# A change to a kernel

A Trainium2 kernel in raw Bass. Each change is traced through the code before it is run; then its result is given, and at the end why.

## The inputs

From the reference program:

~~~python
kernel_name = 'mk_flamingo_gated_d1_seqx_r2_4c112f'
~~~

The reference program's inputs, by name, type and shape:

~~~text
x: float32 [8, 224, 512]
ctx_1024: float32 [8, 750, 512]
g_xattn: float32 [1]
g_ffn: float32 [1]
L0_xattn_Wq: float32 [512, 512]
L0_xattn_Wk: float32 [512, 512]
L0_xattn_Wv: float32 [512, 512]
L0_xattn_Wo: float32 [512, 512]
L0_xattn_bo: float32 [512]
L0_ffn_gate_w: float32 [8, 512]
L0_ffn_gate_b: float32 [8]
L0_ffn_rms_w: float32 [8]
L0_ffn_w1: float32 [8, 512, 1024]
L0_ffn_b1: float32 [8, 1024]
L0_ffn_w2: float32 [8, 1024, 512]
L0_ffn_b2: float32 [8, 512]
~~~

## The kernel

This version passes the check below. Parts that the changes do not touch are left out, as marked.

~~~python
from contextlib import ExitStack
import concourse.bass as bass
from concourse import mybir
ALU = mybir.AluOpType
ACT = mybir.ActivationFunctionType
F32 = mybir.dt.float32
F32R = mybir.dt.float32r
AX = mybir.AxisListType
P = 128
B, NQ, D = 8, 224, 512
NK = 750
H, DH = 8, 64
G = 4
KC = D // P
QT = NQ // 2
KT = NK // 6
NKT = NK // KT
SCORES = slice(512 - 376, 512 - 376 + NK)
HALVES = [(0, 376), (376, NK)]
# ... lines 20 to 28 left out
TH = PT * P // 2
# ... lines 30 to 32 left out
BLOCKS = [(0, 0), (1, 1), (1, 0), (0, 1)]
# ... lines 34 to 47 left out
def number(item, b):
    kind, db = item[0], item[1]
    n = b + db
    if kind == "B":
        return item[2] + 1
    if kind == "C":
        return n * KC + (item[2] * 2 + item[3] + 1)
    if kind in "OY":
        return n * 2 + (item[2] + 1)
    if kind == "X":
        return n + 1
    if kind == "J":
        return item[2] + 1
    if kind == "K":
        return n * 8 + (item[2] * 4 + item[4] * 2 + item[3] + 1)
# ... lines 63 to 69 stand in the diff
        return n * 16 + (item[2] * 2 + item[3] + 1)
    assert kind in "PD"
    return n * 8 + (item[2] + 1)
SCALER = ("act", "pool")
LATE_HEAD = 4
BANKED = "KQVTOYPBHJ"
RING = 4
Y_BANKS = (3, 0)
def plan(text):
    items = []
    for word in text.split():
        db = {"<": -1, ">": 1}.get(word[1:2], 0)
        items.append((word[0], db, *(int(n) for n in word[1 + abs(db):].split(".") if n)))
# ... lines 83 to 97 stand in the diff
    """),
# ... lines 99 to 122 stand in the diff
        D<7 M1.1 L<1.0 L<1.1 M2.1 D1 M3.1 C>0.0 C>0.1 L>0.0 M4.1 L>0.1 D3 M5.1 C>1.0 M6.1 C>1.1 M7.1 D5 M>0.1
    """),
# ... lines 125 to 145 stand in the diff
    "pool": plan("""
        D<7 M1.1 L<1.0 L<1.1 F M2.1 M3.1 D1 G0 W0.0 G1 W0.1 W0.2 G2 D3 W0.3 Z W0.4 D5 G3 W1.0 D7 W1.1 W1.2 W1.3
# ... lines 148 to 154 stand in the diff
    return "act" if isinstance(b, int) and b == B - 1 and item[2] >= LATE_HEAD else SCALER[item[3]]
def banks(plan, before):
    def in_turn(items):
        items = [i for i in items if i[0] in BANKED]
        return [((n - len(items)) % RING, i) for n, i in enumerate(items)]
    last = {bank: item for bank, item in in_turn(before)}
    out = {}
    for bank, item in in_turn(plan):
        out[item] = (bank, last.get(bank))
        last[bank] = item
# ... lines 165 to 167 left out
def alone(eng, waits_passed):
    eng.sem_inc(waits_passed, 1)
def flamingo_kernel(nc, x, xt, ctx, g_xattn, g_ffn, Wq, Wk, Wv, Wo, bo, gate_w, gate_b, rms_w, w1, b1, w2, b2, out,
                    x2_scratch, xt_scratch):
    FIRST = {eng: [i for i in items if i[1] >= 0] for eng, items in BODY_PLAN.items()}
    bank_of = {
# ... lines 174 to 176 left out
        "last": banks(END_PLAN["pe"], shifted(BODY_PLAN["pe"], -1)),
    }
    out_rows = out.rearrange("b q d -> (b q) d")
    with ExitStack() as st:
        def sem(name):
            return st.enter_context(nc.semaphore(name))
        def alloc(stack, name, shape, dt=F32):
            return stack.enter_context(nc.sbuf_tensor(name, shape, dt))
        ident = alloc(st, "ident", [P, P])
        tanh_g = alloc(st, "tanh_g", [P, 2])
# ... lines 187 to 192 stand in the diff
        ps_scores = [st.enter_context(nc.psum_tensor(f"scores{i}", [P, 1024], F32)) for i in range(2)]
        with ExitStack() as att:
            def a(name, shape, dt=F32):
                return alloc(att, name, shape, dt)
            wk = a("wk", [P, 2, KC, D], F32R)
# ... lines 198 to 204 stand in the diff
            ctx_raw = a("ctx_raw", [P, KC, HK])
            xnT = [a("xnT_hi", [P, KC, NQ], F32R), None]
            with ExitStack() as staging:
                x_turned = alloc(staging, "x_turned", [P, KC, NQ])
            xnT[1] = a("xnT_lo", [P, KC, NQ], F32R)
            with ExitStack() as staging:
# ... lines 211 to 217 stand in the diff
                w_raw = alloc(staging, "w_raw", [P, len(WEIGHT_PIECES), KC, GW])
            probs = a("probs", [P, 4, NK])
            probsT = a("probsT", [P, 2, 3, 2 * NQ], F32R)
            att_tmp = a("att_tmp", [P, NQ])
            att_sum = a("att_sum", [P, NQ])
            attT = a("attT", [P, 2, H // 2, NQ], F32R)
            xres = a("xres", [P, 2, D])
            yT = a("yT", [P, 2, KC, QT])
            xa = a("xa", [P, 2, D])
# ... lines 227 to 261 left out
        in_psum = {k: sem(f"{k}_in_psum") for k in "KQVTOYSPBJ"}
        hi_out = {k: sem(f"{k}_hi_out") for k in "CXKQVTYP"}
        lo_out = {k: sem(f"{k}_lo_out") for k in "CXKQVTOYPBJ"}
# ... lines 265 to 267 left out
        w_loaded = [sem(f"w_loaded{i}") for i in range(len(WEIGHT_PIECES))]
# ... lines 269 to 299 left out
        passed = {k: sem(f"{k}_waits_passed") for k in ("sp", "act", "dve", "pool")}
# ... lines 301 to 306 left out
        def x_source(i):
# ... lines 308 to 310 left out
            kc, half = {"P1": (0, 0), "P2": (2, 0), "P3": (2, 1), "P5": (0, 1)}[name]
# ... lines 312 to 336 left out
        def steps(eng, run, begin=(0, 0, 0)):
            for p in range(NP):
                for j in range(JS):
                    if (p, 0, j) >= begin:
                        run((p, 0, j))
                with eng.Fori(1, NE - 1) as e:
                    for j in range(JS):
# ... lines 344 to 356 stand in the diff
                k0, k1 = HALVES[half]
                for pair in range(2):
                    if isinstance(b, int) and b == 0:
                        dst = ctx_head if half else ctx_raw
                    else:
                        sp.wait_ge(lo_out["C"], b * KC + (half * 2 + pair - 1))
                        alone(sp, passed["sp"])
                        dst = ctx_raw
                    c = slice(2 * pair, 2 * pair + 2)
                    sp.dma_start(dst[:, c, 0:k1 - k0], ctx[b, :, c, k0:k1]).then_inc(ctx_loaded[half][pair], 16)
# ... lines 367 to 373 left out
            def load_xt(b):
                if not (isinstance(b, int) and b == 0):
                    sp.wait_ge(in_psum["Q"], number(("Q", -1, 1, 1), b))
# ... lines 377 to 380 left out
            def store_x2(b, qt):
                sp.wait_ge(lo_out["O"], number(("O", 0, qt), b))
                alone(sp, passed["sp"])
                sp.dma_start(x2_scratch[b, qt * QT:(qt + 1) * QT, :], xres[0:QT, qt, :]).then_inc(x2_stored[qt], 16)
            def store_yT(b, qt):
                sp.wait_ge(lo_out["Y"], number(("Y", 0, qt), b))
# ... lines 387 to 433 left out
            def load_first():
                sp.wait_ge(in_psum["K"], number(("K", 0, 1, 1, 1), B - 1))
                for qt in range(2):
                    sp.wait_ge(yT_stored[qt], 16 * (B // NP))
                load_x_raw(0)
# ... lines 439 to 446 stand in the diff
                if name == "first":
                    sp.wait_ge(pool_w_lo, len(POOL_PIECES))
                    for qt in range(2):
                        load_xres(b, qt)
                else:
                    store_x2(b - 1, 0)
                    store_x2(b - 1, 1)
                    load_xres_next(b)
                for qt in range(2):
                    if name != "first":
                        store_yT(b - 1, qt)
                    if name == "last" and qt == 0:
                        load_first()
                    if name != "last":
                        if name != "first":
                            sp.wait_ge(in_psum["Y"], number(("Y", -1, qt), b))
                        else:
                            sp.wait_ge(ln_var, n_ln(0, 0, qt))
                        alone(sp, passed["sp"])
                        load_x(b + 1, qt)
                if name != "last":
                    load_ctx(b + 1, 1)
                    load_xt(b + 1)
            batches(sp, batch)
            sp.wait_ge(in_psum["Q"], number(("Q", 0, 1, 1), B - 1))
# ... lines 472 to 517 left out
        def _(pe):
            def three(bank, parts, first=True, last=True):
                n, total = 0, 3 * len(parts)
                for s, m in parts:
                    for i, j in ((0, 0), (0, 1), (1, 0)):
                        mm = pe.matmul(bank, s[i], m[j], start=first and n == 0, stop=last and n == total - 1)
                        n += 1
                return mm
            def transposes(bank, tile, rows, cols):
                for c in range(KC):
# ... lines 528 to 534 stand in the diff
                if kind != "H":
                    n = number(item, b)
                if kind in BANKED:
                    i, before = bank_table[item]
                    bank = ps[i]
                    if before is not None and before[0] == "H":
                        name = MIX[before[2]]
                        if name == "P1":
                            pe.wait_ge(p1_out, 1)
                        else:
                            pe.wait_ge(sum_out, SUMS.index(LAST_SUM[name]) + 1)
                    elif before is not None:
                        pe.wait_ge(lo_out[before[0]], number(before, b))
                if kind == "H":
                    return product((0, 0, 0), item[2])
                db = item[1]
                if kind == "Y":
                    pe.wait_ge(ln_out, n_out(b + db, item[2]))
                    last = transposes(bank, xa[:, item[2], :], QT, P)
                elif kind == "J":
                    pe.wait_ge(wq_summed, item[2] + 1)
                    last = pe.matmul(bank[:, 0:GW], mean_of[:, :], yT[:, item[2]].rearrange("p c k -> p (c k)")[:, 0:GW], start=True, stop=True)
                elif kind == "K":
                    _, _, g, p, half = item
                    k0, k1 = HALVES[half]
                    cols = slice((2 * g + p) * P, (2 * g + p + 1) * P)
                    keys = slice(k0, k1)
                    for c in range(KC):
                        pe.wait_ge(lo_out["C"], number(("C", db, half, c // 2), b))
                        last = three(bank[:, 0:k1 - k0], [([wk[:, s, c, cols] for s in range(2)],
                                                           [ctxT[:, s, c, keys] for s in range(2)])],
                                     first=c == 0, last=c == KC - 1)
                elif kind == "Q":
                    _, _, g, p = item
                    pe.wait_ge(lo_out["X"], number(("X", db), b))
                    cols = slice((2 * g + p) * P, (2 * g + p + 1) * P)
# ... lines 571 to 582 stand in the diff
                    pe.wait_ge(lo_out["K"], number(("K", db, g, hh // 2, 1), b))
                    pe.wait_ge(lo_out["Q"], number(("Q", db, g, hh // 2), b))
                    if not (isinstance(b, int) and n <= 2):
                        pe.wait_ge(exp_out, n - 2)
                    rows = slice(qt * QT, (qt + 1) * QT)
                    for k0, k1 in HALVES:
                        for s in range(2):
                            last = pe.matmul(ps_scores[qt][0:QT, SCORES.start + k0:SCORES.start + k1],
                                             qst[g][:, s, hh, rows], kst[g][:, hh, k0:k1], start=s == 0, stop=s == 1)
                elif kind == "T":
                    _, _, h, k = item
                    if k == 0:
                        for qt in range(2):
                            pe.wait_ge(probs_scaled[qt], (b + db) * H + (h + 1))
                    for kt in range(2 * k, 2 * k + 2):
                        for qt in range(2):
                            at = (kt % 2) * NQ + qt * QT
                            last = pe.transpose(bank[0:KT, at:at + QT],
                                                probs[0:QT, (h % 2) * 2 + qt, kt * KT:(kt + 1) * KT],
                                                ident[0:QT, 0:QT])
                elif kind == "P":
# ... lines 604 to 614 stand in the diff
                                             start=kt == 0 and s == 0, stop=kt == NKT - 1 and s == 1)
                elif kind == "O":
                    qt = item[2]
                    pe.wait_ge(att_lo, (b + db + 1) * (H // 2))
                    rows = slice(qt * QT, (qt + 1) * QT)
                    last = three(bank[0:QT, :], [([attT[:, s, c, rows] for s in range(2)],
                                                  [wo[:, s, c, :] for s in range(2)]) for c in range(KC)])
                elif kind == "B":
                    pe.wait_ge(b2_loaded, 16)
                    pe.wait_ge(small_set, 1)
                    last = pe.matmul(bank[:, :], ones8, b2_rows, start=True, stop=True)
                last.then_inc(in_psum[kind], 1)
            def product(g, i):
# ... lines 628 to 640 left out
                if last_reader and not early(g, 1 - last_reader[0]):
                    pe.wait_ge(sum_out, upto(NS, g, NS * last_reader[0] + SUMS.index(last_reader[1]) + 1))
# ... lines 643 to 651 left out
            def second(g, t):
# ... lines 653 to 658 left out
                if early(g, 1) and t < RING:
                    if t == 0:
                        pe.wait_ge(lo_out["B"], 1)
                        pe.wait_ge(lo_out["P"], B * H)
                        pe.wait_ge(lo_out["O"], B * 2)
                        pe.wait_ge(sum_out, NS)
                else:
                    if at(g, (0, 0, 1)) and t < 2:
                        pe.wait_ge(lo_out["Y"], B * 2 - 1 + t)
                    pe.wait_ge(y_added, upto(NM, g, t - 3))
                bank = ps[(3 * j + t) % RING]
# ... lines 670 to 676 left out
            def last_y(qt):
                pe.wait_ge(ln_out, n_out(B - 1, qt))
                pe.wait_ge(y_added, qt + 4)
                transposes(ps[Y_BANKS[qt]], xa[:, qt, :], QT, P).then_inc(in_psum["Y"], 1)
            pe.wait_ge(consts_set, 4)
            def weights_split(n):
                pool_n = sum(1 for k in POOL_PIECES if k < n)
                if n > pool_n:
                    pe.wait_ge(w_lo, n - pool_n)
                if pool_n:
# ... lines 687 to 707 stand in the diff
                    if part == 0:
                        pe.wait_ge(gate_split, 2)
                        if p:
# ... lines 711 to 713 left out
                    terms = [("P1", 0), ("P2", 2)] if part == 0 else [("P1", 0), ("P5", 0), ("P3", 2)]
# ... lines 715 to 748 left out
        def _(dve):
            def split_w(i):
# ... lines 751 to 753 left out
                cols = slice(g * GW, (g + 1) * GW)
# ... lines 755 to 766 left out
            def lnorm_apply(which, b, src, dst, slot):
                dve.wait_ge(ln_rstd, n_ln(which, b, slot % 2))
                dve.tensor_scalar(dst, src, mean_var[0:QT, slot, 0:1], rstd[0:QT, slot:slot + 1],
# ... lines 770 to 776 stand in the diff
                if kind == "L":
                    which, qt = item[2:]
                    if which == 0:
                        dve.wait_ge(x_loaded[qt], (b + db) * 16 + 16)
                        return lnorm_stats(0, b + db, xa[0:QT, qt, :], qt)
                    dve.wait_ge(lo_out["O"], number(("O", db, qt), b))
                    return lnorm_stats(1, b + db, xres[0:QT, qt, :], 2 + qt)
                if kind == "A":
                    which, qt = item[2:]
                    return lnorm_apply(which, b + db, xres[0:QT, qt, :], xa[0:QT, qt, :], 2 * which + qt)
# ... lines 787 to 794 left out
                if kind == "J":
                    i = WEIGHT_PIECES.index(("wq", item[2]))
                    dve.wait_ge(in_psum["J"], item[2] + 1)
                    mean = ps[bank_table[item][0]][:, 0:GW]
                    dve.tensor_tensor(w_raw[:, i], w_raw[:, i], mean.unsqueeze(1).to_broadcast([P, KC, GW]),
                                      ALU.subtract).then_inc(lo_out["J"], 1)
                    return
                if kind == "X":
                    dve.wait_ge(hi_out["X"], number(item, b))
                    sub(xnT[1][:, :, :], x_turned[:, :, :], xnT[0][:, :, :]).then_inc(lo_out["X"], 1)
# ... lines 805 to 811 left out
                if kind == "C":
                    if db:
                        return
                    _, _, half, pair = item
# ... lines 816 to 819 left out
                    sub(ctxT[:, 1, c, k0:k1], src[:, c, 0:k1 - k0], ctxT[:, 0, c, k0:k1]).then_inc(lo_out["C"], 1)
# ... lines 821 to 827 left out
                if kind == "B":
                    dve.wait_ge(in_psum["B"], 1)
                    dve.tensor_copy(b2_sum[:, :], ps[bank_table[item][0]][:, :]).then_inc(lo_out["B"], 1)
                    return
                bank = ps[bank_table[item][0]]
                n = number(item, b)
                dve.wait_ge(hi_out[kind], n)
                if kind == "K":
                    _, _, g, p, half = item
                    keys = slice(*HALVES[half])
                    n = keys.stop - keys.start
                    sub(kst[g][64:128, 2 * p, keys], bank[0:64, 0:n], kst[g][0:64, 2 * p, keys])
                    last = sub(kst[g][0:64, 2 * p + 1, keys], bank[64:128, 0:n], kst[g][64:128, 2 * p + 1, keys])
                elif kind == "Q":
                    _, _, g, p = item
                    for odd in range(2):
                        src = slice(64 * odd, 64 * odd + 64)
                        for to in range(2):
                            last = dve.scalar_tensor_tensor(
# ... lines 847 to 856 stand in the diff
                last.then_inc(lo_out[kind], 1)
            def special(item, b, bank_table):
                kind, db = item[0], item[1]
                if kind == "S":
                    _, _, h, qt = item[:4]
                    i = (h % 2) * 2 + qt
                    n = number(item, b)
                    dve.wait_ge(in_psum["S"], n)
                    if h == 0:
                        dve.wait_ge(ln_rstd, n_ln(0, b + db, qt))
# ... lines 867 to 869 left out
                    if h == 0:
                        dve.wait_ge(q_scale_set, (b + db) * 2 + (qt + 1))
# ... lines 872 to 874 left out
                elif kind == "R":
                    _, _, h, qt = item[:4]
# ... lines 877 to 879 left out
                elif kind == "M":
                    _, _, h, qt = item
# ... lines 882 to 886 left out
                elif kind == "D":
                    h = item[2]
                    n = number(item, b)
                    bank = ps[bank_table[("P", db, h)][0]] if ("P", db, h) in bank_table else ps[RING - 1]
                    rows = slice(64 * (h % 2), 64 * (h % 2) + 64)
                    dve.wait_ge(hi_out["P"], n)
                    if h % 2 == 0 and not (isinstance(b, int) and n == 1):
                        dve.wait_ge(att_lo, (b + db) * (H // 2) + h // 2)
                    last = dve.tensor_tensor(att_sum[rows, :], bank[rows, 0:NQ], att_tmp[rows, :], ALU.add)
                    last.then_inc(lo_out["P"], 1)
                elif kind == "O":
                    qt = item[2]
                    n = number(item, b)
                    dve.wait_ge(in_psum["O"], n)
                    dve.wait_ge(xres_biased, n)
                    dve.scalar_tensor_tensor(xres[0:QT, qt, :], ps[bank_table[item][0]][0:QT, :], tanh_g[0:QT, 0:1],
# ... lines 903 to 909 stand in the diff
            def split_x(p, i):
                dve.wait_ge(x_hi, p * NM + i + 1)
                sub(xs[:, i, 1], x_source(i), xs[:, i, 0]).then_inc(x_split, 1)
            def h_sums(g, name):
                product, other, q, after = {"U2": ("P6", 4, 3, None), "C11": ("P2", 4, 0, None),
                                            "U3": ("P7", 3, 2, None), "C22": ("P5", 2, 1, "U3"),
                                            "V": ("P5", 3, 3, "U3"), "C21": ("P4", 2, 2, "C22"),
                                            "C12": ("P3", 3, 3, "V")}[name]
                dve.wait_ge(mix_psum, upto(NM, g, MIX.index(product) + 1))
                if name == "U3" and at(g, (0, 0, 0)):
                    after = "U2"
                if after:
                    dve.wait_ge(sum_out, upto(NS, g, SUMS.index(after) + 1))
# ... lines 923 to 930 left out
            def h_low(g, q):
                ht, half = BLOCKS[q]
                cols = slice(half * TH, (half + 1) * TH)
                dve.wait_ge(h_act, upto(4, g, q + 1))
                sub(hs[g[2] % 2][:, 1, ht, cols], h_full[:, q, :], hs[g[2] % 2][:, 0, ht, cols]).then_inc(h_split, 1)
            def add_up(g, t):
                p, e, j = g
                first = isinstance(e, int) and (e, j) == (0, 0)
# ... lines 939 to 960 left out
            def tiles(g, before):
                for t in range(PT):
                    if before:
                        add_up(before, t)
                    if t < 2 and g:
                        h_low(g, t + 2)
                    if at(before or g, (0, NE - 1, JS - 2)) and t in (2, 4, 6):
# ... lines 968 to 976 stand in the diff
                chained[0] += 1
                dve.wait_ge(gate_step, chained[0])
            chained = [0]
# ... lines 980 to 1010 left out
            def split_gate():
# ... lines 1012 to 1015 left out
                sub(gate_st[:, :, NE:2 * NE], gate_raw[:, :, :], gate_st[:, :, 0:NE]).then_inc(gate_split, 1)
# ... lines 1017 to 1033 left out
            for t in range(NM):
                add_up((NP - 1, NE - 1, JS - 1), t)
                result(1, t)
        @block.scalar
# ... lines 1038 to 1044 stand in the diff
                    i = (h % 2) * 2 + qt
                    act.wait_ge(inv_out, number(item, b))
                    alone(act, passed["act"])
                    copy(probs[0:QT, i, :], probs[0:QT, i, :],
# ... lines 1049 to 1052 left out
                if kind == "N":
                    name, g = WEIGHT_PIECES[item[2]]
                    if item[2] not in POOL_PIECES:
                        w = {"wk": wk, "wq": wq, "wv": wv}[name]
                        if name == "wq":
                            act.wait_ge(lo_out["J"], g + 1)
                        else:
                            act.wait_ge(w_loaded[item[2]], 16)
                        copy(w[:, 0, :, g * GW:(g + 1) * GW], w_raw[:, item[2]]).then_inc(w_hi, 1)
                    return
                if kind == "C":
                    _, _, half, pair = item
# ... lines 1065 to 1069 left out
                    act.wait_ge(ctx_loaded[half][pair], 16)
                    copy(ctxT[:, 0, c, k0:k1], src[:, c, 0:k1 - k0]).then_inc(hi_out["C"], 1)
# ... lines 1072 to 1077 left out
                if kind == "X":
                    act.wait_ge(xt_loaded, n * 16)
                    copy(xnT[0][:, :, :], x_turned[:, :, :]).then_inc(hi_out["X"], 1)
                    return
                if kind == "S":
                    _, _, h, qt = item[:4]
                    i = (h % 2) * 2 + qt
                    act.wait_ge(max_out, n)
                    if not (isinstance(b, int) and n <= 4):
                        act.wait_ge(in_psum["T"], number(("T", db, h, 2), b) - 6)
# ... lines 1088 to 1091 left out
                if kind == "P":
                    here, there = (0, 64) if item[2] % 2 == 0 else (64, 0)
                    act.wait_ge(in_psum["P"], n)
                    if not (isinstance(b, int) and n <= 2):
                        act.wait_ge(lo_out["P"], n - 2)
                    copy(att_tmp[here:here + 64, :],
                         ps[bank_table[item][0]][there:there + 64, 0:NQ]).then_inc(hi_out["P"], 1)
                    return
                bank = ps[bank_table[item][0]]
                act.wait_ge(in_psum[kind], n)
                if kind == "Y":
                    if not (isinstance(b, int) and b + db == 0):
                        act.wait_ge(yT_stored[item[2]], (b + db) * 16)
                    copy(yT[:, item[2]], bank[:, 0:KC * QT].rearrange("p (c k) -> p c k", c=KC)).then_inc(lo_out["Y"], 1)
                    return
                elif kind == "K":
                    _, _, g, p, half = item
                    keys = slice(*HALVES[half])
                    n = keys.stop - keys.start
                    copy(kst[g][0:64, 2 * p, keys], bank[0:64, 0:n])
                    last = copy(kst[g][64:128, 2 * p + 1, keys], bank[64:128, 0:n])
                elif kind == "Q":
                    _, _, g, p = item
                    for odd in range(2):
                        for to in range(2):
# ... lines 1117 to 1125 stand in the diff
                last.then_inc(hi_out[kind], 1)
            def round_x(p, i):
                if MIX[i] in X_MIXED:
                    act.wait_ge(x_mixed, p * 4 + X_MIXED.index(MIX[i]) + 1)
# ... lines 1130 to 1136 stand in the diff
                    act.wait_ge(mix_psum, upto(NM, (0, NE - 1, JS - 1), i + 1))
                copy(xs[:, i, 0], x_source(i)).then_inc(x_hi, 1)
            def keep_p1(g):
                act.wait_ge(mix_psum, upto(NM, g, 1))
                if not early(g, 1):
                    act.wait_ge(sum_out, upto(NS, g, SUMS.index("C11") + 1 - NS))
                    alone(act, passed["act"])
                copy(h_sum[:, 4, :], product_bank(g, "P1")[:, 0:TH]).then_inc(p1_out, 1)
            def gelu(g, q):
                p, e, j = g
                ht, half = BLOCKS[q]
                if at(g, (0, 0, 0)) and q == 0:
                    act.wait_ge(b1_loaded, 16)
                act.wait_ge(sum_out, upto(NS, g, SUMS.index(("C11", "C22", "C21", "C12")[q]) + 1))
                src = h_sum[:, q, :]
                if at(g, (0, 0, 0)) and q == 0:
                    act.wait_ge(in_psum["S"], number(("S", 0, H - 1, 1), B - 1))
# ... lines 1154 to 1160 left out
                act.activation(hs[j % 2][:, 0, ht, half * TH:(half + 1) * TH], src, ACT.Gelu,
                               bias=bias).then_inc(h_act, 1)
            def hidden(g, i):
                if i == 0:
                    keep_p1(g)
# ... lines 1166 to 1177 stand in the diff
                act.wait_ge(yT_stored[qt], (B - 1) * 16)
                copy(yT[:, qt], ps[Y_BANKS[qt]][:, 0:KC * QT].rearrange("p (c k) -> p c k", c=KC)
                     ).then_inc(lo_out["Y"], 1)
            def step(g):
# ... lines 1182 to 1186 left out
                for i in range(NM):
                    hidden(g, i)
                    if closing and j == 1 and i in (0, 2):
                        half = i // 2
                        act.wait_ge(gate_psum, 2 * p + half + 1)
                        if p:
                            act.wait_ge(out_ready, PT)
                        copy(gate_lt[:, half * TH:(half + 1) * TH], mb[3][0:16, 0:TH]).then_inc(gate_copied, 1)
# ... lines 1195 to 1203 left out
        def _(pool):
# ... lines 1205 to 1209 left out
            pool.memset(mean_of[:, :], 1.0 / D).then_inc(consts_set, 1)
# ... lines 1211 to 1215 left out
            def handle(item, b):
                kind, db = item[0], item[1]
                if kind == "M" and scaler(item, b) == "pool":
                    _, _, h, qt = item[:4]
# ... lines 1220 to 1224 left out
                elif kind == "D" and item[2] % 2:
                    pair = item[2] // 2
                    n = (b + db) * (H // 2) + (pair + 1)
                    pool.wait_ge(lo_out["P"], number(item, b))
                    if pair == 0 and not (isinstance(b, int) and b == 0):
                        pool.wait_ge(in_psum["O"], (b + db) * 2)
# ... lines 1231 to 1237 left out
                elif kind == "G":
                    pool.wait_ge(in_psum["S"], number(("S", 0, G - 1, 1), B - 1))
                    mix_x(0, item[2])
                elif kind == "W":
                    if item[2]:
                        pool.wait_ge(in_psum["P"], number(("P", 0, H - 1), B - 1))
                    elif item[3] == 1:
                        pool.wait_ge(in_psum["P"], number(("P", 0, G - 1), B - 1))
# ... lines 1246 to 1248 left out
                elif kind == "Z":
                    pool.wait_ge(in_psum["Q"], number(("Q", 0, 1, 1), B - 1))
                    pool.memset(ones8, 1.0).then_inc(small_set, 1)
                elif kind == "C" and db:
                    _, _, half, pair = item
                    c = slice(2 * pair, 2 * pair + 2)
# ... lines 1255 to 1261 stand in the diff
                    pool.wait_ge(hi_out["C"], number(item, b))
                    alone(pool, passed["pool"])
                    pool.tensor_tensor(ctxT[:, 1, c, k0:k1], ctx_raw[:, c, 0:k1 - k0],
                                       ctxT[:, 0, c, k0:k1].bitcast(F32), ALU.subtract).then_inc(lo_out["C"], 1)
                elif kind == "L":
                    which, qt = item[2:]
                    inv_sqrt(which, b + db, 2 * which + qt)
                elif kind == "N" and item[2] in POOL_PIECES:
                    name, g = WEIGHT_PIECES[item[2]]
                    w = {"wk": wk, "wq": wq, "wv": wv, "wo": wo}[name]
                    cols = slice(g * GW, (g + 1) * GW)
                    n = POOL_PIECES.index(item[2]) + 1
                    if n == 1:
                        pool.wait_ge(lo_out["C"], KC)
                        pool.wait_ge(w_lo, len(WEIGHT_PIECES) - len(POOL_PIECES))
                    if name == "wq":
                        pool.wait_ge(lo_out["J"], g + 1)
                    else:
                        pool.wait_ge(w_loaded[item[2]], 16)
                    pool.tensor_copy(w[:, 0, :, cols], w_raw[:, item[2]]).then_inc(pool_w_hi, 1)
# ... lines 1282 to 1334 left out
            def split_w2(g):
# ... lines 1336 to 1341 left out
                pool.tensor_copy(w[:, 0], w2_stage[:, :, :]).then_inc(w2_hi, 1)
                pool.wait_ge(w2_hi, upto(1, g, 1))
                alone(pool, passed["pool"])
# ... lines 1345 to 1351 stand in the diff
            def step(g):
                p, e, j = g
                closing = isinstance(e, int) and e == NE - 1
# ... lines 1355 to 1422 left out
~~~

## The check

Each version is built for the chip and then run in the instruction-level simulator with its race detector on. The run must end, and the outputs must be finite and agree with the reference within bounds. A version can fail by a data race, a semaphore race, a deadlock, NaN or inf, wrong values, a read of memory that it has not written, or a refusal by the build. The simulator fills memory that was never written with NaN and refuses most reads of bytes that still belong to an earlier tile. The race detector takes semaphore waits and drains, with what follows from them, as order. Queue order serves between TensorE's matmuls and transposes, except in the row-tile case below; on another engine it does not order a compute instruction's write after an earlier compute instruction's read, whatever the distance. It also counts as data races, when nothing orders them, two engines on one PSUM bank and 32-partition quadrant, reads included; two matmuls from different row tiles of one tiling mode into one bank and quadrant; and two Pool instructions in which different Q7 cores both read or both write the same 16 partitions, the cores being counted from each operand's start partition. A wait on an engine's compute instruction covers its earlier compute instructions. Most reads of SBUF or PSUM bytes last written under another tensor's name are refused, padding included.

## Change 1, to the kernel above

~~~diff
--- before.py
+++ after.py
@@ -63,7 +63,7 @@
     if kind == "Q":
         return n * 4 + (item[2] * 2 + item[3] + 1)
     if kind == "V":
-        return n * 12 + (item[2] * 6 + item[3] + 1)
+        return n * NKT + (item[2] + 1)
     if kind == "T":
         return n * 24 + (item[2] * 3 + item[3] + 1)
     if kind in "SRM":
@@ -83,15 +83,15 @@
     return items
 HEAD_PLAN = {
     "pe": plan("""
-        K0.0.0 J0 K0.1.0 V0.0 Q0.0 K0.0.1 V0.1 J1 K0.1.1 S0.0 S0.1 Q0.1 V0.2 V0.3 V0.4 S1.0 V0.5 S1.1
+        K0.0.0 J0 K0.1.0 V0 Q0.0 K0.0.1 V1 J1 K0.1.1 S0.0 S0.1 Q0.1 V2 V3 V4 S1.0 V5 S1.1
     """),
     "act": plan("""
-        N0 C0.0 C0.1 C1.0 N1 N2 X K0.0.0 C1.1 K0.1.0 V0.0 Q0.0 K0.0.1 V0.1 K0.1.1 S0.0 Q0.1 V0.2 S0.1 V0.3
-        V0.4 M0.0 S1.0 V0.5 S1.1
+        N0 C0.0 C0.1 C1.0 N1 N2 X K0.0.0 C1.1 K0.1.0 V0 Q0.0 K0.0.1 V1 K0.1.1 S0.0 Q0.1 V2 S0.1 V3
+        V4 M0.0 S1.0 V5 S1.1
     """),
     "dve": plan("""
-        N0 C0.0 C0.1 I0 J0 N1 N2 X K0.0.0 C1.0 L0.0 L0.1 C1.1 K0.1.0 V0.0 I1 J1 Q0.0 K0.0.1 V0.1 S0.0 K0.1.1
-        R0.0 V0.2 S0.1 Q0.1 V0.3 V0.4 S1.0 R0.1 S1.1 V0.5
+        N0 C0.0 C0.1 I0 J0 N1 N2 X K0.0.0 C1.0 L0.0 L0.1 C1.1 K0.1.0 V0 I1 J1 Q0.0 K0.0.1 V1 S0.0 K0.1.1
+        R0.0 V2 S0.1 Q0.1 V3 V4 S1.0 R0.1 S1.1 V5
     """),
     "pool": plan("""
         L0.0 L0.1 N3 N4 N5 N6 M0.1 N7
@@ -99,24 +99,24 @@
 }
 BODY_PLAN = {
     "pe": plan("""
-        K1.0.0 T0.0 Q1.0 K1.1.0 T0.1 T0.2 S2.0 S2.1 O<0 K1.0.1 O<1 P0 T1.0 K1.1.1 T1.1 V1.0 S3.0 S3.1 T1.2 Y<0
-        V1.1 P1 Y<1 S4.0 T2.0 T2.1 T2.2 V1.2 S4.1 P2 T3.0 T3.1 V1.3 S5.0 T3.2 Q1.1 V1.4 S5.1 P3 V1.5 V>0.0 T4.0
-        T4.1 S6.0 S6.1 T4.2 K>0.0.0 V>0.1 P4 S7.0 V>0.2 T5.0 T5.1 K>0.1.0 T5.2 Q>0.0 S7.1 P5 T6.0
-        K>0.0.1 V>0.3 T6.1 V>0.4 S>0.0 T6.2 Q>0.1 S>0.1 K>0.1.1 P6 T7.0 T7.1 S>1.0 T7.2 V>0.5 P7 S>1.1
+        K1.0.0 T0.0 Q1.0 K1.1.0 T0.1 T0.2 S2.0 S2.1 O<0 K1.0.1 O<1 P0 T1.0 K1.1.1 T1.1 S3.0 S3.1 T1.2 Y<0
+        P1 Y<1 S4.0 T2.0 T2.1 T2.2 S4.1 P2 T3.0 T3.1 S5.0 T3.2 Q1.1 S5.1 P3 V>0 T4.0
+        T4.1 S6.0 S6.1 T4.2 K>0.0.0 V>1 P4 S7.0 V>2 T5.0 T5.1 K>0.1.0 T5.2 Q>0.0 S7.1 P5 T6.0
+        K>0.0.1 V>3 T6.1 V>4 S>0.0 T6.2 Q>0.1 S>0.1 K>0.1.1 P6 T7.0 T7.1 S>1.0 T7.2 V>5 P7 S>1.1
     """),
     "act": plan("""
-        T0.0 K1.0.0 Q1.0 K1.1.0 T0.1 T0.2 M1.0 K1.0.1 P0 S2.0 T1.0 S2.1 T1.1 K1.1.1 V1.0 T1.2 M2.0 S3.0 Y<0 V1.1
-        P1 Y<1 S3.1 T2.0 T2.1 T2.2 M3.0 V1.2 S4.0 P2 T3.0 T3.1 S4.1 V1.3 T3.2 Q1.1 P3 V1.4 S5.0 M4.0 V1.5 S5.1
-        V>0.0 T4.0 T4.1 T4.2 S6.0 K>0.0.0 M5.0 S6.1 X> P4 V>0.1 V>0.2 M6.0 T5.0 T5.1 K>0.1.0 T5.2 Q>0.0 P5
-        T6.0 S7.0 S7.1 K>0.0.1 V>0.3 T6.1 V>0.4 M7.0 T6.2 S>0.0 Q>0.1 M>0.0 K>0.1.1 P6 T7.0 S>0.1 T7.1 T7.2
-        V>0.5 S>1.0 P7 S>1.1
+        T0.0 K1.0.0 Q1.0 K1.1.0 T0.1 T0.2 M1.0 K1.0.1 P0 S2.0 T1.0 S2.1 T1.1 K1.1.1 T1.2 M2.0 S3.0 Y<0
+        P1 Y<1 S3.1 T2.0 T2.1 T2.2 M3.0 S4.0 P2 T3.0 T3.1 S4.1 T3.2 Q1.1 P3 S5.0 M4.0 S5.1
+        V>0 T4.0 T4.1 T4.2 S6.0 K>0.0.0 M5.0 S6.1 X> P4 V>1 V>2 M6.0 T5.0 T5.1 K>0.1.0 T5.2 Q>0.0 P5
+        T6.0 S7.0 S7.1 K>0.0.1 V>3 T6.1 V>4 M7.0 T6.2 S>0.0 Q>0.1 M>0.0 K>0.1.1 P6 T7.0 S>0.1 T7.1 T7.2
+        V>5 S>1.0 P7 S>1.1
     """),
     "dve": plan("""
         D<7 T0.0 K1.0.0 Q1.0 K1.1.0 T0.1 R1.0 R1.1 O<0 T0.2 S2.0 K1.0.1 L<1.0 S2.1 O<1 D0 T1.0 A<1.0 L<1.1 T1.1
-        K1.1.1 S3.0 R2.0 R2.1 A<1.1 V1.0 T1.2 S3.1 V1.1 R3.0 D1 R3.1 T2.0 S4.0 T2.1 T2.2 V1.2 S4.1 T3.0 D2 T3.1
-        V1.3 R4.0 R4.1 L>0.0 S5.0 T3.2 Q1.1 S5.1 V1.4 R5.0 D3 V1.5 L>0.1 V>0.0 T4.0 T4.1 S6.0 R5.1
-        S6.1 T4.2 K>0.0.0 X> V>0.1 R6.0 D4 V>0.2 R6.1 T5.0 T5.1 S7.0 K>0.1.0 T5.2 Q>0.0 S7.1 D5 R7.0 T6.0
-        K>0.0.1 V>0.3 S>0.0 T6.1 V>0.4 T6.2 R7.1 S>0.1 R>0.0 Q>0.1 K>0.1.1 D6 R>0.1 T7.0 T7.1 T7.2 V>0.5 S>1.0
+        K1.1.1 S3.0 R2.0 R2.1 A<1.1 T1.2 S3.1 R3.0 D1 R3.1 T2.0 S4.0 T2.1 T2.2 S4.1 T3.0 D2 T3.1
+        R4.0 R4.1 L>0.0 S5.0 T3.2 Q1.1 S5.1 R5.0 D3 L>0.1 V>0 T4.0 T4.1 S6.0 R5.1
+        S6.1 T4.2 K>0.0.0 X> V>1 R6.0 D4 V>2 R6.1 T5.0 T5.1 S7.0 K>0.1.0 T5.2 Q>0.0 S7.1 D5 R7.0 T6.0
+        K>0.0.1 V>3 S>0.0 T6.1 V>4 T6.2 R7.1 S>0.1 R>0.0 Q>0.1 K>0.1.1 D6 R>0.1 T7.0 T7.1 T7.2 V>5 S>1.0
         S>1.1
     """),
     "pool": plan("""
@@ -125,21 +125,21 @@
 }
 END_PLAN = {
     "pe": plan("""
-        K1.0.0 S2.0 T0.0 V1.0 S2.1 T0.1 O<0 T0.2 O<1 P0 T1.0 K1.1.0 Y<0 S3.0 T1.1 K1.0.1 T1.2 Q1.0 S3.1 K1.1.1
-        Q1.1 P1 T2.0 S4.0 T2.1 S4.1 T2.2 V1.1 P2 T3.0 T3.1 V1.2 S5.0 T3.2 S5.1 Y<1 V1.3 P3 S6.0 T4.0 S6.1 T4.1
-        T4.2 V1.4 V1.5 S7.0 P4 T5.0 S7.1 T5.1 T5.2 B0 P5 H0 T6.0 T6.1 T6.2 H1 H2 P6 T7.0 T7.1 T7.2 H3 P7 H4 H5
+        K1.0.0 S2.0 T0.0 S2.1 T0.1 O<0 T0.2 O<1 P0 T1.0 K1.1.0 Y<0 S3.0 T1.1 K1.0.1 T1.2 Q1.0 S3.1 K1.1.1
+        Q1.1 P1 T2.0 S4.0 T2.1 S4.1 T2.2 P2 T3.0 T3.1 S5.0 T3.2 S5.1 Y<1 P3 S6.0 T4.0 S6.1 T4.1
+        T4.2 S7.0 P4 T5.0 S7.1 T5.1 T5.2 B0 P5 H0 T6.0 T6.1 T6.2 H1 H2 P6 T7.0 T7.1 T7.2 H3 P7 H4 H5
         H6 O0 O1
     """),
     "act": plan("""
-        K1.0.0 V1.0 T0.0 M1.0 T0.1 T0.2 S2.0 T1.0 P0 S2.1 K1.1.0 M2.0 Y<0 T1.1 K1.0.1 T1.2 S3.0 Q1.0 S3.1 K1.1.1
-        Q1.1 P1 T2.0 T2.1 M3.0 T2.2 V1.1 S4.0 S4.1 P2 T3.0 T3.1 M4.0 T3.2 V1.2 S5.0 M4.1 S5.1 V1.3 Y<1 P3 T4.0
-        M5.0 T4.1 T4.2 S6.0 V1.4 S6.1 V1.5 M5.1 U0 U1 P4 T5.0 M6.0 M6.1 T5.1 T5.2 S7.0 S7.1 U2 P5 U3 H0 T6.0
+        K1.0.0 T0.0 M1.0 T0.1 T0.2 S2.0 T1.0 P0 S2.1 K1.1.0 M2.0 Y<0 T1.1 K1.0.1 T1.2 S3.0 Q1.0 S3.1 K1.1.1
+        Q1.1 P1 T2.0 T2.1 M3.0 T2.2 S4.0 S4.1 P2 T3.0 T3.1 M4.0 T3.2 S5.0 M4.1 S5.1 Y<1 P3 T4.0
+        M5.0 T4.1 T4.2 S6.0 S6.1 M5.1 U0 U1 P4 T5.0 M6.0 M6.1 T5.1 T5.2 S7.0 S7.1 U2 P5 U3 H0 T6.0
         M7.0 T6.1 T6.2 M7.1 U4 U5 P6 T7.0 T7.1 T7.2 H1 H2 P7 H3 U6 H4 H5 H6
     """),
     "dve": plan("""
-        H0 R1.0 D<7 K1.0.0 V1.0 S2.0 S2.1 T0.0 O<0 R1.1 T0.1 L<1.0 T0.2 O<1 L<1.1 A<1.0 R2.0 R2.1 D0 T1.0 K1.1.0
-        S3.0 A<1.1 T1.1 K1.0.1 S3.1 T1.2 R3.0 Q1.0 R3.1 K1.1.1 Q1.1 D1 T2.0 T2.1 S4.0 T2.2 V1.1 S4.1 R4.0 D2
-        T3.0 T3.1 R4.1 S5.0 T3.2 V1.2 S5.1 V1.3 R5.0 S6.0 D3 R5.1 S6.1 T4.0 T4.1 T4.2 V1.4 V1.5 R6.0 R6.1 S7.0
+        H0 R1.0 D<7 K1.0.0 S2.0 S2.1 T0.0 O<0 R1.1 T0.1 L<1.0 T0.2 O<1 L<1.1 A<1.0 R2.0 R2.1 D0 T1.0 K1.1.0
+        S3.0 A<1.1 T1.1 K1.0.1 S3.1 T1.2 R3.0 Q1.0 R3.1 K1.1.1 Q1.1 D1 T2.0 T2.1 S4.0 T2.2 S4.1 R4.0 D2
+        T3.0 T3.1 R4.1 S5.0 T3.2 S5.1 R5.0 S6.0 D3 R5.1 S6.1 T4.0 T4.1 T4.2 R6.0 R6.1 S7.0
         D4 T5.0 S7.1 U0 T5.1 T5.2 B0 U1 R7.0 D5 U2 R7.1 T6.0 T6.1 T6.2 H1 H2 U3 D6 U4 T7.0 T7.1 T7.2 U5 H3 D7 U6
         H4 H5 H6 O0 O1 L1.0 L1.1 A1.0 A1.1
     """),
@@ -148,7 +148,7 @@
         W1.4 L1.0 L1.1
     """),
 }
-WEIGHT_PIECES = [("wk", 0), ("wq", 0), ("wv", 0), ("wk", 1), ("wq", 1), ("wv", 1), ("wo", 0), ("wo", 1)]
+WEIGHT_PIECES = [("wk", 0), ("wq", 0), ("wv", 0), ("wv", 1), ("wk", 1), ("wq", 1), ("wo", 0), ("wo", 1)]
 POOL_PIECES = (3, 4, 5, 6, 7)
 GW = G * DH
 def scaler(item, b):
@@ -187,6 +187,9 @@
         minus_half = alloc(st, "minus_half", [P, 16])
         mean_of = alloc(st, "mean_of", [P, P])
         b1T = alloc(st, "b1T", [P, NE * HT])
+        vst = [None, None, None]
+        with ExitStack() as staging:
+            vst[1] = alloc(staging, "values1", [P, NKT, G // 2, 4, DH], F32R)
         w2_stage = alloc(st, "w2_stage", [P, 2, D])
         w2s = [alloc(st, "w2s0", [P, 2, 2, D], F32R), None]
         ps = [st.enter_context(nc.psum_tensor(f"bank{i}", [P, 512], F32)) for i in range(RING)]
@@ -198,7 +201,7 @@
             wv = a("wv", [P, 2, KC, D], F32R)
             ctxT = a("ctxT", [P, 2, KC, NK], F32R)
             wq = a("wq", [P, 2, KC, D], F32R)
-            kst, vst, qst = [None] * 2, [None] * 2, [None] * 2
+            kst, qst = [None] * 2, [None] * 2
             kst[0] = a("keys0", [P, G, NK], F32R)
             vst[0] = a("values0", [P, NKT, G // 2, 4, DH], F32R)
             qst[0] = a("queries0", [P, 2, G, NQ], F32R)
@@ -211,7 +214,7 @@
                 ctx_head = alloc(staging, "ctx_head", [P, KC, NK - HK])
             kst[1] = a("keys1", [P, G, NK], F32R)
             a("above_keys1", [P, P])
-            vst[1] = a("values1", [P, NKT, G // 2, 4, DH], F32R)
+            vst[2] = a("values2", [P, NKT, G // 2, 4, DH], F32R)
             qst[1] = a("queries1", [P, 2, G, NQ], F32R)
             wo = a("wo", [P, 2, KC, D], F32R)
             with ExitStack() as staging:
@@ -344,13 +347,16 @@
                         run((p, e, j))
                 for j in range(JS):
                     run((p, NE - 1, j))
+        def values(odd, g):
+            return vst[0] if g == 0 else vst[1 + odd]
         def batches(eng, run, name=None):
             def of(plans):
                 return plans[name] if name else None
-            run("first", of(FIRST), 0)
-            with eng.Fori(1, B - 1) as b:
-                run("middle", of(BODY_PLAN), b)
-            run("last", of(END_PLAN), B - 1)
+            run("first", of(FIRST), 0, 0)
+            with eng.Fori(1, B - 2, 2) as b:
+                run("middle", of(BODY_PLAN), b, 1)
+                run("middle", of(BODY_PLAN), b + 1, 0)
+            run("last", of(END_PLAN), B - 1, 1)
         @block.sync
         def _(sp):
             def load_ctx(b, half):
@@ -439,8 +445,9 @@
                 sp.wait_ge(in_psum["S"], number(("S", 0, G - 1, 1), B - 1))
                 load_w1((0, 0, 0))
                 sp.dma_start(b1T[:, :], b1).then_inc(b1_loaded, 16)
-            def batch(name, plan, b):
+            def batch(name, plan, b, odd):
                 if name == "last":
+                    sp.wait_ge(in_psum["P"], (B - 1) * H)
                     load_w2((0, 0, 0))
                 if name != "last":
                     load_ctx(b + 1, 0)
@@ -528,7 +535,7 @@
                     t = pe.transpose(bank[:, c * rows:(c + 1) * rows], tile[0:rows, c * cols:(c + 1) * cols],
                                      ident[0:rows, 0:rows])
                 return t
-            def make(item, b, bank_table):
+            def make(item, b, odd, bank_table):
                 kind = item[0]
                 if kind in "RMDLAWGUZCNFXI":
                     return
@@ -571,12 +578,11 @@
                     last = three(bank[:, 0:NQ], [([wq[:, s, c, cols] for s in range(2)],
                                                   [xnT[s][:, c, :] for s in range(2)]) for c in range(KC)])
                 elif kind == "V":
-                    _, _, g, t = item
+                    t = item[2]
                     pe.wait_ge(lo_out["C"], number(("C", db, int((t + 1) * KT > HK), 1), b))
                     keys = slice(t * KT, (t + 1) * KT)
-                    cols = slice(g * G * DH, (g + 1) * G * DH)
-                    last = three(bank[0:KT, 0:G * DH], [([ctxT[:, s, c, keys] for s in range(2)],
-                                                         [wv[:, s, c, cols] for s in range(2)]) for c in range(KC)])
+                    last = three(bank[0:KT, :], [([ctxT[:, s, c, keys] for s in range(2)],
+                                                  [wv[:, s, c, :] for s in range(2)]) for c in range(KC)])
                 elif kind == "S":
                     _, _, h, qt = item[:4]
                     g, hh = h // G, h % G
@@ -604,11 +610,11 @@
                     h = item[2]
                     g, hh = h // G, h % G
                     odd = h % 2
-                    pe.wait_ge(lo_out["V"], number(("V", db, g, NKT - 1), b))
+                    pe.wait_ge(lo_out["V"], number(("V", db, NKT - 1), b))
                     for kt in range(NKT):
                         if kt % 2 == 0:
                             pe.wait_ge(lo_out["T"], number(("T", 0, h, kt // 2), b))
-                        v = vst[g][0:KT, kt, hh // 2, 2 * odd:2 * odd + 2, :].rearrange("p s d -> p (s d)")
+                        v = values(odd, g)[0:KT, kt, hh // 2, 2 * odd:2 * odd + 2, :].rearrange("p s d -> p (s d)")
                         for s in range(2):
                             last = pe.matmul(bank[:, 0:NQ], v,
                                              probsT[0:KT, s, kt // 2, (kt % 2) * NQ:(kt % 2 + 1) * NQ],
@@ -687,21 +693,23 @@
                     pe.wait_ge(pool_w_lo, pool_n)
             def early_items(plan):
                 for item in plan:
-                    if item[0] in "KQV" and item[1] == 0:
+                    if item[0] == "V" and item[1] == 0:
+                        weights_split(WEIGHT_PIECES.index(("wv", 1)) + 1)
+                    elif item[0] in "KQ" and item[1] == 0:
                         weights_split(WEIGHT_PIECES.index((f"w{item[0].lower()}", item[2])) + 1)
                     elif item[0] == "T":
                         weights_split(6)
                     yield item
             for item in early_items(HEAD_PLAN["pe"]):
-                make(item, 0, bank_of["head"])
-            def batch(name, plan, b):
+                make(item, 0, 0, bank_of["head"])
+            def batch(name, plan, b, odd):
                 if name == "first":
                     for item in early_items(plan):
-                        make(item, b, bank_of[name])
+                        make(item, b, odd, bank_of[name])
                     weights_split(len(WEIGHT_PIECES))
                 else:
                     for item in plan:
-                        make(item, b, bank_of[name])
+                        make(item, b, odd, bank_of[name])
             batches(pe, batch, "pe")
             def gate(p, part):
                 if part < 2:
@@ -770,7 +778,7 @@
                                   ALU.subtract, ALU.mult).then_inc(ln_out, 1)
             def sub(out, a_, b_):
                 return dve.tensor_tensor(out, a_, b_.bitcast(F32), ALU.subtract)
-            def drain(item, b, bank_table):
+            def drain(item, b, odd, bank_table):
                 kind, db = item[0], item[1]
                 if kind in "RMDPSO":
                     return special(item, b, bank_table)
@@ -847,10 +855,12 @@
                                 qst[g][64 * to:64 * to + 64, 1, 2 * p + odd, :], bank[src, 0:NQ], DH ** -0.5,
                                 qst[g][src, 0, 2 * p + odd, :].bitcast(F32), ALU.mult, ALU.subtract)
                 elif kind == "V":
-                    _, _, g, t = item
-                    last = sub(vst[g][0:KT, t, :, 1:3, :],
-                               bank[0:KT, 0:G * DH].rearrange("p (a s d) -> p a s d", a=2, s=2),
-                               vst[g][0:KT, t, :, 0::3, :])
+                    t = item[2]
+                    for g in range(2):
+                        v = values((odd + db) % 2, g)
+                        last = sub(v[0:KT, t, :, 1:3, :],
+                                   bank[0:KT, g * GW:(g + 1) * GW].rearrange("p (a s d) -> p a s d", a=2, s=2),
+                                   v[0:KT, t, :, 0::3, :])
                 elif kind == "T":
                     k = item[3]
                     last = sub(probsT[0:KT, 1, k, :], bank[0:KT, 0:2 * NQ], probsT[0:KT, 0, k, :])
@@ -903,7 +913,7 @@
                                              xres[0:QT, qt, :], ALU.mult, ALU.add).then_inc(lo_out["O"], 1)
             dve.wait_ge(consts_set, 4)
             for item in HEAD_PLAN["dve"]:
-                drain(item, 0, bank_of["head"])
+                drain(item, 0, 0, bank_of["head"])
             dve.wait_ge(bo_loaded, 16)
             dve.wait_ge(tanh_done, 1)
             dve.tensor_scalar(bo_t[:, :], bo_t[:, :], tanh_g[:, 0:1], None, ALU.mult).then_inc(bo_scaled, 1)
@@ -968,9 +978,9 @@
                         split_x(1, t // 2 - 1)
                     if at(before or g, (0, NE - 1, JS - 1)) and t % 2 == 0 and t // 2 + 3 < POOL_LOWS:
                         split_x(1, t // 2 + 3)
-            def batch(name, plan, b):
+            def batch(name, plan, b, odd):
                 for item in plan:
-                    drain(item, b, bank_of[name])
+                    drain(item, b, odd, bank_of[name])
             batches(dve, batch, "dve")
             def chain(ins):
                 ins.then_inc(gate_step, 1)
@@ -1038,7 +1048,7 @@
         def _(act):
             def copy(dst, src, scale=1.0):
                 return act.activation(dst, src, ACT.Copy, scale=scale)
-            def hi(item, b, bank_table):
+            def hi(item, b, odd, bank_table):
                 kind, db = item[0], item[1]
                 if kind == "M" and scaler(item, b) == "act":
                     _, _, h, qt = item
@@ -1117,9 +1127,12 @@
                             last = copy(qst[g][64 * to:64 * to + 64, 0, 2 * p + odd, :],
                                         bank[64 * odd:64 * odd + 64, 0:NQ], scale=DH ** -0.5)
                 elif kind == "V":
-                    _, _, g, t = item
-                    last = copy(vst[g][0:KT, t, :, 0::3, :],
-                                bank[0:KT, 0:G * DH].rearrange("p (a s d) -> p a s d", a=2, s=2))
+                    t = item[2]
+                    if db:
+                        act.wait_ge(in_psum["P"], number(("P", 0, G - 1), b))
+                    for g in range(2):
+                        last = copy(values((odd + db) % 2, g)[0:KT, t, :, 0::3, :],
+                                    bank[0:KT, g * GW:(g + 1) * GW].rearrange("p (a s d) -> p a s d", a=2, s=2))
                 elif kind == "T":
                     k = item[3]
                     last = copy(probsT[0:KT, 0, k, :], bank[0:KT, 0:2 * NQ])
@@ -1130,7 +1143,7 @@
                 else:
                     act.wait_ge(x_raw_loaded, 32 * p + 32)
                 if p == 0:
-                    act.wait_ge(in_psum["V"], number(("V", 0, 1, 5), B - 1))
+                    act.wait_ge(in_psum["V"], number(("V", 0, NKT - 1), B - 1))
                     act.wait_ge(in_psum["Q"], number(("Q", 0, 1, 1), B - 1))
                     act.wait_ge(in_psum["S"], number(("S", 0, G - 1, 1), B - 1))
                 else:
@@ -1166,12 +1179,12 @@
                 if i in (2, 4, 5, 6):
                     gelu(g, (2, 4, 5, 6).index(i))
             for item in HEAD_PLAN["act"]:
-                hi(item, 0, bank_of["head"])
+                hi(item, 0, 0, bank_of["head"])
             act.wait_ge(g_loaded, 32)
             act.activation(tanh_g[:, :], tanh_g[:, :], ACT.Tanh).then_inc(tanh_done, 1)
-            def batch(name, plan, b):
+            def batch(name, plan, b, odd):
                 for item in plan:
-                    hi(item, b, bank_of[name])
+                    hi(item, b, odd, bank_of[name])
             batches(act, batch, "act")
             def last_y(qt):
                 act.wait_ge(in_psum["Y"], number(("Y", 0, qt), B - 1))
@@ -1255,7 +1268,7 @@
                     k0, k1 = HALVES[half]
                     if pair == 0:
                         pool.wait_ge(in_psum["K"], number(("K", 0, 1, 1, half), b))
-                        pool.wait_ge(in_psum["V"], number(("V", 0, 1, 5 if half else 3), b))
+                        pool.wait_ge(in_psum["V"], number(("V", 0, 5 if half else 3), b))
                     pool.wait_ge(ctx_loaded[half][pair], (b + db) * 16 + 16)
                     alone(pool, passed["pool"])
                     pool.tensor_copy(ctxT[:, 0, c, k0:k1], ctx_raw[:, c, 0:k1 - k0]).then_inc(hi_out["C"], 1)
@@ -1345,7 +1358,7 @@
                 pool.tensor_tensor(w[:, 1], w2_stage[:, :, :], w[:, 0].bitcast(F32), ALU.subtract).then_inc(w2_split, 1)
             for item in HEAD_PLAN["pool"]:
                 handle(item, 0)
-            def batch(name, plan, b):
+            def batch(name, plan, b, odd):
                 for item in plan:
                     handle(item, b)
             batches(pool, batch, "pool")
~~~

### Trace

1. Hunks in order.
- `number`: V counts `n * NKT + (item[2] + 1)`, 6 per batch in place of 12.
- Plans: V items lose the group index. The `V1.x` items go, `V0`..`V5` stay, and `V>0`..`V>5` stay in the body.
- `WEIGHT_PIECES`: `("wv", 1)` moves to index 3, `wk 1` to 4, `wq 1` to 5.
- `vst` has three entries. `vst[1]` ("values1") is staged below `w2_stage`/`w2s0`; `vst[2]` ("values2") takes the old place of values1.
- `values(odd, g)` is new. `batches` passes `odd` and runs `Fori(1, B - 2, 2)` with two bodies.
- sp: in "last", a wait on `in_psum["P"]` of `(B - 1) * H` before `load_w2`.
- pe: `make` takes `odd`; V writes a whole 512-column bank; P reads `values(odd, g)`; `early_items` waits for `wv 1`.
- dve and act: V drains both groups through `values((odd + db) % 2, g)`. act adds a wait on `in_psum["P"]` when `db`.
- act `round_x` and pool `C`: V counts renumbered. pool `batch` takes `odd`.

2. Counts. Batch 0 raises V to 6, and each later batch adds 6. `number(("V", 0, NKT - 1), B - 1)` is 48. Pool C uses t = 5 or 3: tile 3 ends at key 500, past 376, and tiles 0..3 cover every key of half 0. These agree.

3. Loop. With B = 8, the old `Fori(1, B - 1)` lay between batch 0 and batch 7, so its end is exclusive. `Fori(1, 6, 2)` gives b = 1, 3, 5, and the bodies run 1/2, 3/4, 5/6 with odd = 1 then 0. Batch 7 gets odd = 1. Parity matches batch number throughout.

4. Space. values1 is 6·2·4·64·4 = 12288 bytes. `w2_stage` is 4096 and `w2s0` is 8192, together 12288. The staged region is exactly refilled, and values2 has the size of the tensor it replaced, so there is no net growth.

5. Can V in the head get its weights? `weights_split(4)`: pool_n = 1 (index 3), so the waits are `w_lo` ≥ 3 and `pool_w_lo` ≥ 1. Pool N3 waits `lo_out["C"]` ≥ 4 and `w_lo` ≥ 3. dve's N0, N1, N2 and all four C items stand before `K0.1.0` and `V0` in its plan, so they do not depend on V0. No cycle shows. The `pool_w_lo` increments are in left-out lines.

6. V output: `bank[0:KT, :]` is 125 x 512 fp32, exactly one 2 KiB bank, which the Trainium skill's PSUM page allows for one matmul. ACT's two copies read `g * GW:(g + 1) * GW`, 0:256 and 256:512. Only the second increments `hi_out`, which covers the earlier one. dve waits on that before its two subtractions. Columns 0::3 take the high part and 1:3 the low part, so all four slots of a tile are written.

7. Who writes and reads each `vst` entry? In the head, V has db = 0 and odd = 0, so writes go to `vst[0]` and `vst[1]`. In batch 0's body, `V>t` has db = 1, so writes go to `vst[0]` and `vst[2]`. The reader is the P branch:
`odd = h % 2`
`v = values(odd, g)[0:KT, kt, hh // 2, 2 * odd:2 * odd + 2, :]`
Is the `odd` given to `values` still the batch parity? The context line `odd = h % 2` assigns the same local name as the new parameter of `make`, and it runs before the call. `values` therefore receives head parity.

8. Consequence in batch 0. P0..P3 have g = 0 and use `vst[0]`, whatever odd is. P4 has g = 1, odd = 0: `vst[1]`, correct by accident. P5 has g = 1, odd = 1: `vst[2]`, where batch 0's values never go. P7 does the same.

9. What does `vst[2]` hold when P5 runs? The pe body order filtered for batch 0 is `V>0 T4.0 T4.1 T4.2 K>0.0.0 V>1 P4 V>2 T5.0 T5.1 K>0.1.0 T5.2 Q>0.0 P5 T6.0 K>0.0.1 V>3`, with S items not banked. P5 waits on `number(("V", 0, NKT - 1), 0)` = 6, the head's V only.
- Counting from V>0 in the ring of four, `K>0.0.0` reuses V>0's bank and waits its `lo_out`; `T5.1` reuses V>1's; `T5.2` reuses V>2's. So tiles 0..2 of values2 are already written, with batch 1's values.
- Tiles 3..5 come from `V>3`, `V>4`, `V>5`, all of which follow P5 on the PE. The PSUM page states that matmuls start and complete in program order, and ACT's copy for V>3 waits `in_psum["V"]`. No write of tile 3 can precede the read by P5 at kt = 3.
That read takes bytes never written under the name values2. They are raw NaN fill, or left from a staged tensor sharing the address.

10. Could a race come first? Tiles 0..2 are ordered by the bank waits of step 9. The later V>3 write is ordered after P5 through `in_psum["V"]`. `V>0` waits for P3 (`number(("P", 0, G - 1), 0)` = 4) before overwriting `vst[0]`. So nothing unordered precedes P5 on values2.

11. The other `odd` names: `for odd in range(2)` in the Q branches of `drain` and `hi` also rebinds, but only in a call that handles Q, so V calls see the parameter. That place is sound.

12. Last batch: odd = 1 should read `vst[2]`, but P4 and P6 read `vst[1]`, which overlaps `w2_stage`. The sp wait for P ≥ 56 covers batches 0..6 only, so the W2 load races or overwrites there. It is met long after P5 of batch 0.

13. Weighing. The shadowed `odd` sends head 5 of batch 0 to values2 tiles 3..5 before any instruction has written them, on every schedule. That is met first. If it showed as NaN fill, the report could read as NaN; the wrong batch's values and the W2 overlap come after. The forecast is a refused read of unwritten memory.

Verdict before the run: it reads memory that it has not written, or goes out of bounds (chance of passing: 2 in 100).

### Result

The version read memory that it had not written, or went out of bounds.

~~~text
RuntimeError: Attempt to read data for sbuf tensor values2 (id: 28) accessed memory that's uninitialized
~~~

## Trying a fix

Steps 7 to 9 found this fault: `odd = h % 2` replaces the batch parity before `values(odd, g)`, so P5 of batch 0 reads tile 3 of `values2`, the tensor in the message, before anything wrote it. The head parity needs its own name, for the slot slice only.

~~~diff
--- before.py
+++ after.py
@@ -610,10 +610,10 @@
                     h = item[2]
                     g, hh = h // G, h % G
-                    odd = h % 2
+                    side = h % 2
                     pe.wait_ge(lo_out["V"], number(("V", db, NKT - 1), b))
                     for kt in range(NKT):
                         if kt % 2 == 0:
                             pe.wait_ge(lo_out["T"], number(("T", 0, h, kt // 2), b))
-                        v = values(odd, g)[0:KT, kt, hh // 2, 2 * odd:2 * odd + 2, :].rearrange("p s d -> p (s d)")
+                        v = values(odd, g)[0:KT, kt, hh // 2, 2 * side:2 * side + 2, :].rearrange("p s d -> p (s d)")
                         for s in range(2):
                             last = pe.matmul(bank[:, 0:NQ], v,
~~~

Even batches now read `values1` and odd ones `values2`, matching the writer's `(odd + db) % 2`. The last batch reads `values2`, so the sp wait for P at 56 covers every read of `values1` before `load_w2`. No count or byte changes. With the V1 items gone, the printed plans still run in the ring of four without a cycle, and `round_x` keeps its Q wait behind the last K. Left-out uses of the old V order remain the risk; a pass is likely. Chance of passing: 85 in 100.

The patched version passed the check.

The run confirms, in the simulator and not on a chip, that the name binding was the fault and that no second one stood behind it in the check. The patch cures it: each P takes the tiles of its own batch. It adds no wait and gives up no part of the change. The Q branches of `drain` and `hi` rebind `odd` too, harmlessly, since only V uses the parity there.

## Why change 1 failed

The deciding rule is Python's name binding in the code: an assignment in a function replaces its parameter for the rest of that call.

`odd = h % 2` stands in the kernel before the change too. There `make` had no parameter of that name and `vst[g]` took no parity, so nothing was lost by the assignment.

A chip would be harmed (not run): head 5 of batch 0 would multiply unwritten bytes and batch 1's tiles.

The trace in hindsight. The forecast was right. Step 7 decided it by finding the rebinding, and step 9 placed the first unwritten tile. Recounted from `V>0` as 0, `K>0.0.0` is 4, `T5.1` is 9 and `T5.2` is 11, reusing the banks of `V>0`, `V>1` and `V>2`; P5 is 13, before `V>3`. Step 5 rested on the left-out `pool_w_lo` increments; the run of the patched version, which keeps the same head plan, settles that doubt for the simulator. The second fault of step 12, P4 and P6 of batch 7 reading `vst[1]` while W2 loads, is absent from the patched version: the parity is 1 there, so they read `vst[2]`.

To carry over. When a change adds a parameter to a long function, look for a branch that assigns the same name before the new use, and work out which buffer the rebound value selects and when that buffer is first written.
